# A change to a kernel

A Trainium2 kernel in raw Bass for eight cores. Each change is traced through the code before it is run; then its result is given, and at the end why.

## The inputs

From the reference program:

~~~python
kernel_name = 'mk_seq_preln_d1_jaxref_1024_e77b6c'
~~~

The reference program's inputs, by name, type and shape, before any split over the cores:

~~~text
L0_attn_x: float32 [8, 4096, 1024]
L0_attn_norm_weight: float32 [1024]
L0_attn_w_qkv: float32 [384, 1024]
L0_attn_temperature: float32 [8, 1, 1]
L0_attn_w_out: float32 [1024, 128]
L0_ffn_W_Q: float32 [1024, 1024]
L0_ffn_W_K: float32 [1024, 1024]
L0_ffn_W_O: float32 [1024, 1024]
L0_ffn_W_inv: float32 [1024, 1024]
L0_ffn_V_fwd: float32 [8, 1024, 64]
L0_ffn_W_fwd: float32 [8, 1024, 64]
L0_ffn_U_fwd: float32 [8, 1024, 64]
L0_ffn_b_fwd: float32 [8, 1024]
L0_ffn_V_inv: float32 [8, 1024, 64]
L0_ffn_W_inv_exp: float32 [8, 1024, 64]
L0_ffn_U_inv: float32 [8, 1024, 64]
L0_ffn_b_inv: float32 [8, 1024]
L0_ffn_router_w1: float32 [1024, 1024]
L0_ffn_router_b1: float32 [1024]
L0_ffn_router_w2: float32 [8, 1024]
L0_ffn_router_b2: float32 [8]
L0_ffn_alpha_bi: float32 []
L0_ffn_expert_bias: float32 [8]
~~~

## The kernel

This version passes the check below. Parts that the changes do not touch are left out, as marked.

~~~python
import numpy as np
import concourse.bass as bass
import concourse.mybir as mybir
from concourse.bass_utils import run_bass_kernel_spmd
F32 = mybir.dt.float32
BF16 = mybir.dt.bfloat16
AF = mybir.ActivationFunctionType
ALU = mybir.AluOpType
AX = mybir.AxisListType
D = 1024
T = 4096
NCH = 8
HEADS = 8
KEXP = 8
KR = 512
TILE = 512
NT = T // TILE
EPS_LN = 1e-5
EPS_RMS = 1e-6
def _pack_cm(m):
    r, c = m.shape
    return np.ascontiguousarray(
        m.reshape(r // 128, 128, c).transpose(1, 0, 2).reshape(128, -1))
def _pack_halves(m):
    p = _pack_cm(m).reshape(128, NCH, 2, 512)
    return np.ascontiguousarray(p.transpose(0, 2, 1, 3).reshape(128, -1))
def _tiles(xb):
    return np.ascontiguousarray(
        xb.reshape(NT, TILE, NCH, 128).transpose(0, 3, 2, 1).reshape(NT * 128, NCH * TILE))
def _host_prep(inp):
# ... lines 31 to 58 left out
    for name, key in (("r2b", "router_b2"), ("eb", "expert_bias")):
        col = np.zeros((128, 1), dtype=np.float32)
        col[0:16, 0] = np.tile(g["L0_ffn_" + key].reshape(8), 2)
# ... lines 62 to 87 left out
FOLD = {"UO": 0, "hF": 16, "M": 32, "vF": 48, "hI": 56, "vI": 72, "C": 80, "BF": 88, "BI": 96, "end": 104}
def _pieces():
    order = []
    for t in range(NT):
        order += [("x", t, 0), ("x", t, 1)]
    for q in (0, 2):
        order += [("U", q), ("U", q + 1), ("WOT", q), ("WOT", q + 1)]
    order += [("R1T", q) for q in range(2)]
    order += [("WQ", q) for q in range(4)]
    order += [("R1T", q) for q in range(2, 4)]
    return {p: i for i, p in enumerate(order)}
PIECE = _pieces()
def rch(ap_, c, w=TILE):
    return ap_[:, c * w:(c + 1) * w]
PROJ_AT = [(), (0,), (1, 2), (), (3,), (4, 5), (6, 7), ()]
def _vorder():
    order = []
    for s in range(NT):
        for k in range(NCH):
            if s + 1 < NT:
                order += [(s + 1, "proj", p) for p in PROJ_AT[k]]
        if s >= 1:
            order += [(s - 1, "out", k) for k in range(NCH)]
        for k in range(NCH):
            order += [(s, "yw", k), (s, "xv", k)]
    order += [(NT - 1, "out", k) for k in range(4)]
    return {g: i for i, g in enumerate(order)}
VSLOT = _vorder()
END_BANKS = (0, 1, 2, 7)
def vslot(s, what, k):
    return VSLOT[(s, what, k)]
def build_program():
    nc = bass.Bass("TRN2", target_bir_lowering=False)
    dx = nc.dram_tensor("xT", [NT * 128, NCH * TILE], F32, kind="ExternalInput").ap()
    dout = nc.dram_tensor("outT", [NT * 128, NCH * TILE], F32, kind="ExternalOutput").ap()
    dwts = nc.dram_tensor("wts_by_expert", [NT - 1, 16, TILE], BF16).ap()
# ... lines 124 to 135 left out
    ]:
        dw[name] = nc.dram_tensor(name, shape, F32, kind="ExternalInput").ap()
    def sb(name, shape, dtype):
        return nc.alloc_sbuf_tensor(name, shape, dtype).ap()
# ... lines 140 to 143 left out
    R1Tb = nc.alloc_sbuf_tensor("R1Tb", [128, NCH * D], BF16)
    Bfi = R1Tb.ap()
    R1Tb = R1Tb.ap()
    BF, BI = Bfi[:, 0:NCH * KR], Bfi[:, NCH * KR:2 * NCH * KR]
    UO = sb("UO", [128, NCH * D], BF16)
# ... lines 149 to 155 left out
    m2b = sb("m2b", [128, TILE], F32)
    varb = sb("varb", [128, TILE], F32)
    ssb0 = sb("ssb0", [128, TILE], F32)
# ... lines 159 to 162 left out
    negid = sb("negid", [128, 128], BF16)
    invd = sb("invd", [128, 128], BF16)
# ... lines 165 to 188 left out
    sumM = sb("sumM", [128, 8], F32)
# ... lines 190 to 192 left out
    SBUF_TOP = 229344
    base = (nc._sbuf_addr_for_side("left") + 31) // 32 * 32
    KB = 1024
    def at(name, shape, dtype, off):
        size = int(np.prod(shape[1:])) * mybir.dt.size(dtype)
        assert base + off + size <= SBUF_TOP, (name, base + off + size - SBUF_TOP)
        return nc.alloc_sbuf_tensor_at(name, shape, dtype, offset=base + off).ap()
    Ub = at("Ub", [128, NCH * D], BF16, 0)
    WINTb = at("WINTb", [128, NCH * D], BF16, 0)
    WINb = at("WINb", [128, NCH * D], BF16, 0)
    WOTb = at("WOTb", [128, NCH * D], BF16, 16 * KB)
    Vfb = at("Vfb", [128, NCH * KR], BF16, 16 * KB)
    Wiyb = at("Wiyb", [128, NCH * KR], BF16, 16 * KB)
    Vixb = at("Vixb", [128, NCH * KR], BF16, 24 * KB)
    Wfb = at("Wfb", [128, NCH * KR], BF16, 24 * KB)
    WQb = at("WQb", [128, NCH * D], BF16, 32 * KB)
    WKb = at("WKb", [128, NCH * D], BF16, 32 * KB)
# ... lines 210 to 218 left out
    nsqj = at("nsqj", [128, TILE], BF16, 94 * KB)
    ssb = [ssb0, at("ssb1", [128, TILE], F32, 95 * KB)]
    woutb = at("woutb", [128, D], BF16, 100 * KB)
    simsb = at("simsb", [128, 128], F32, 51 * KB)
    colsb = at("colsb", [128, 128], F32, 52 * KB)
    Ab = at("Ab", [128, 128], BF16, 53 * KB)
    ybuf = [at("ybuf0", [128, NCH * TILE], F32, 64 * KB),
            at("ybuf1", [128, NCH * TILE], F32, 0),
            at("ybuf2", [128, NCH * TILE], F32, 16 * KB)]
    cumS = at("cumS", [128, NCH * TILE], F32, 32 * KB)
    P2 = at("P2", [128, NCH * TILE], BF16, 48 * KB)
    yn = [at("yn0", [128, NCH * TILE], BF16, 88 * KB), at("yn1", [128, NCH * TILE], BF16, 56 * KB)]
    ysq0 = at("ysq0", [128, NCH * TILE], BF16, 80 * KB)
    hsb = [at(f"hsb{i}", [128, TILE], BF16, (80 + i if i < 6 else 94 + i) * KB) for i in range(8)]
    lgsb = at("lgsb", [128, TILE], F32, 46 * KB)
    accM = at("accM", [128, TILE], F32, 86 * KB)
    hiM = at("hiM", [128, TILE], BF16, 96 * KB)
    loM = at("loM", [128, TILE], BF16, 97 * KB)
    hiS = at("hiS", [128, TILE], BF16, 98 * KB)
    loS = at("loS", [128, TILE], BF16, 99 * KB)
    bank = [nc.alloc_psum_tensor(f"pb{i}", [128, 512], F32).ap() for i in range(8)]
    bank16 = [x.bitcast(BF16) for x in bank]
    names = (
        "ld_wqkv0", "ld_wqkv1", "ld_gamma", "ld_temp", "ld_mask", "ld_identf", "ld_r1b", "ld_r2b", "ld_eb",
        "ld_alpha", "ld_alpha16", "ld_nvinv", "ld_identb", "ld_wout", "ld_R2", "ld_sel", "ld_Esel", "ld_bT",
        "ld_WINT", "ld_Vf", "ld_Vix", "ld_WIN", "ld_Wiy",
        "ld_WK", "ld_Wf", "st_in0", "st_in1", "st_in2", "st_in3", "st_in4", "st_in5", "st_cast", "y_in0", "y_in1", "y_in2", "out_st",
        "consts", "wq_gv", "wq_ga", "wq_mean", "wq_c", "a_msq", "a_sq", "a_sqv", "a_m2", "a_var", "a_ln", "a_s",
        "a_qkv", "a_ev", "a_tr", "a_trs", "a_gram", "a_nsq",
        "eth", "n_sum", "n_sqrt", "n_max", "n_rec", "n_scl", "t_rk", "rk_row", "t_col", "colsb",
        "s_scale", "s_mask", "s_max", "s_exp", "s_sum", "s_rec", "s_A", "t_wat", "wat",
        "t_bO", "bO", "bias2", "fold_mm", "fold_a", "fold_v", "proj0", "res0",
        "cast", "sq", "sumM", "sumS", "hiM", "hiS", "splitM", "splitS", "negm", "msq", "negm_sb", "m2",
        "var", "ln", "rstd", "cen", "norm", "h_mm", "gelu", "lg_mm", "lg_ev", "lt", "smax", "ssub", "sexp",
        "ssum", "srec", "snv", "wprod", "wts", "wt", "wfm", "w_out", "w_in", "wmul", "e_mm", "e_ev", "v_mm", "v_ev", "carry",
    )
    S = {n: nc.alloc_semaphore(n) for n in names}
    def tensor_program(e):
        def column_sums(t_bank, lhs, src, done):
            for c in range(NCH):
                i = e.matmul(bank[t_bank], lhs, rch(src, c), start=(c == 0), stop=(c == NCH - 1))
            i.then_inc(done, 1)
        def cast(*piece):
            e.wait_ge(S["st_cast"], PIECE[piece] + 1)
        def a_stats(t, h):
            b = t % 2
            if t >= 2 and h == 0:
                e.wait_ge(S["a_var"], t - 1)
            e.wait_ge(S["a_sq"], 2 * t + h + 1)
            cast("x", t, h)
            for c in range(4 * h, 4 * h + 4):
                if c == 5:
                    e.wait_ge(S["a_sqv"], t + 1)
                e.matmul(bank[b][0:64, :], negid[:, 0:64], rch(x16[t % 3], c), start=(c == 0),
                         stop=(c == NCH - 1), tile_position=(0, 0))
                i = e.matmul(bank[b][64:128, :], invd[:, 0:64], rch(xsq, c), start=(c == 0),
                             stop=(c == NCH - 1), tile_position=(0, 64))
            i.then_inc(S["a_msq"], 1)
        def a_qkv(t, oc, h):
            g = 3 * t + oc
            cast("x", t, h)
            if g >= 4 and h == 0:
                e.wait_ge(S["a_ev"], g - 3)
            for c in range(4 * h, 4 * h + 4):
                if g == 0:
                    e.wait_ge(S["wq_c"], c + 1)
                i = e.matmul(bank[2 + g % 4], wqc[:, c * 384 + oc * 128:c * 384 + (oc + 1) * 128],
                             rch(x16[t % 3], c), start=(c == 0), stop=(c == NCH - 1))
            if h == 1:
                i.then_inc(S["a_qkv"], 1)
        def a_transpose(t):
            e.wait_ge(S["a_ev"], 3 * t + 2)
            if t >= 1:
                e.wait_ge(S["a_trs"], t)
            for k in range(4):
                e.transpose(bank16[6][:, k * 256:k * 256 + 128],
                            qk[t % 2][:, k * 128:(k + 1) * 128], identb)
                i = e.transpose(bank16[6][:, k * 256 + 128:k * 256 + 256],
                                qk[t % 2][:, TILE + k * 128:TILE + (k + 1) * 128], identb)
            i.then_inc(S["a_tr"], 1)
        def a_gram(t):
            e.wait_ge(S["a_trs"], t + 1)
            for k in range(4):
                i = e.matmul(bank[7][:, 0:128], trs[t % 2][:, k * 256:k * 256 + 128],
                             trs[t % 2][:, k * 256 + 128:k * 256 + 256],
                             start=(t == 0 and k == 0), stop=(t == NT - 1 and k == 3))
            i.then_inc(S["a_gram"], 1)
        e.wait_ge(S["consts"], 1)
        for c in range(NCH):
            e.wait_ge(S["wq_gv" if c < 6 else "wq_ga"], c % 6 + 1)
            i = e.matmul(bank[7][:, 0:384], invd, wqc[:, c * 384:(c + 1) * 384], start=(c == 0),
                         stop=(c == NCH - 1))
# ... lines 311 to 336 left out
        a_transpose(NT - 1)
        def fold_group(g, lhs, lw, lo, rhs, rw, ro):
            if g >= 4:
                e.wait_ge(S["fold_a" if g % 2 == 0 else "fold_v"], (g - 4) // 2 + 1)
            for c in range(NCH):
                i = e.matmul(bank[g % 4], lhs[:, c * lw + lo:c * lw + lo + 128],
                             rhs[:, c * rw + ro:c * rw + ro + 512] if rw < D else
                             rhs.rearrange("p (q c n) -> p q c n", q=4, c=NCH)[:, ro // 256:ro // 256 + 2, c, :],
                             start=(c == 0), stop=(c == NCH - 1))
            i.then_inc(S["fold_mm"], 1)
        def fold_wide(name, k0, k1, lhs, rhs):
            for k in range(k0, k1):
                if name == "M":
                    fold_group(FOLD[name] + k, lhs, D, (k % 8) * 128, rhs, D, (k // 8) * 512)
                elif name == "hF":
                    if k in (0, 2, 4, 6):
                        cast("WQ", k // 2)
                    fold_group(FOLD[name] + k, lhs, 256, (k % 8) // 2 * 2048 + (k % 2) * 128, rhs, 512,
                               (k // 8) * 4096)
                elif name == "UO":
                    fold_group(FOLD[name] + k, lhs, 512, (k % 8) // 4 * 4096 + (k % 4) * 128,
                               rhs, 512, (k // 8) * 4096)
                else:
                    fold_group(FOLD[name] + k, lhs, D, (k % 8) * 128, rhs, 512, (k // 8) * 4096)
        def fold_narrow(name, lhs, rhs):
            for k in range(NCH):
                if name == "vF":
                    fold_group(FOLD[name] + k, lhs, 256, k // 2 * 2048 + (k % 2) * 128, rhs, KR, 0)
                else:
                    fold_group(FOLD[name] + k, lhs, D, k * 128, rhs, KR, 0)
        e.wait_ge(S["a_var"], NT)
        cast("WOT", 1)
        fold_wide("UO", 0, 1, Ub, WOTb)
        a_gram(NT - 1)
        fold_wide("UO", 1, 4, Ub, WOTb)
        cast("U", 3)
        fold_wide("UO", 4, 6, Ub, WOTb)
        e.wait_ge(S["n_rec"], 1)
        e.wait_ge(S["ld_identf"], 16)
        e.wait_ge(S["a_ev"], 3 * NT)
        e.transpose(bank[4][0:1, 0:128], rqk[:, 1:2], identf).then_inc(S["t_rk"], 1)
        fold_wide("UO", 6, 8, Ub, WOTb)
        cast("WOT", 3)
        fold_wide("UO", 8, 10, Ub, WOTb)
        e.wait_ge(S["rk_row"], 1)
        e.matmul(bank[5][:, 0:128], ones1F, rkrow, start=True, stop=True).then_inc(S["t_col"], 1)
        fold_wide("UO", 10, 16, Ub, WOTb)
        e.wait_ge(S["ld_bT"], 16)
        e.wait_ge(S["colsb"], 1)
        for half in range(2):
            for c in range(NCH):
                for j in range(4):
                    i = e.matmul(bank[4][32 * j:32 * j + 32, half * 128:(half + 1) * 128],
                                 bTb[:, c * 32:(c + 1) * 32],
                                 WOTb[:, half * 4096 + c * 512 + j * 128:half * 4096 + c * 512 + (j + 1) * 128],
                                 start=(c == 0), stop=(c == NCH - 1), tile_position=(0, 32 * j))
        i.then_inc(S["t_bO"], 1)
        fold_wide("hF", 0, 2, WQb, R1Tb)
        e.wait_ge(S["s_A"], 1)
        e.wait_ge(S["ld_wout"], 16)
        for half in range(2):
            e.matmul(bank[6 + half], Ab, woutb[:, half * 512:(half + 1) * 512], start=True,
                     stop=True).then_inc(S["t_wat"], 1)
        fold_wide("hF", 2, 6, WQb, R1Tb)
        e.wait_ge(S["wat"], 2)
        e.wait_ge(S["bO"], 1)
        for oc in range(NCH):
            if oc >= 2:
                e.wait_ge(S["res0"], oc - 1)
            e.matmul(bank[4 + oc % 2], WATb[:, oc * 128:(oc + 1) * 128], vfm[:, 0:TILE], start=True,
                     stop=True).then_inc(S["proj0"], 1)
            if oc == 2:
                cast("R1T", 3)
            fold_wide("hF", 6 + oc, 7 + oc, WQb, R1Tb)
        fold_wide("hF", 14, 16, WQb, R1Tb)
        e.wait_ge(S["ld_WINT"], 16)
        fold_wide("M", 0, 16, WINTb, WQb)
        e.wait_ge(S["cast"], NCH)
        column_sums(6, negid, yn[0], S["negm"])
        e.wait_ge(S["sq"], NCH)
        column_sums(7, invd, ysq0, S["msq"])
        e.wait_ge(S["ld_Vf"], 16)
        fold_narrow("vF", WQb, Vfb)
        e.wait_ge(S["fold_a"], FOLD["vF"] // 2)
        e.wait_ge(S["fold_v"], FOLD["vF"] // 2)
        fold_wide("hI", 0, 16, Mb, R1Tb)
        e.wait_ge(S["ld_Vix"], 16)
        fold_narrow("vI", Mb, Vixb)
        e.wait_ge(S["ld_WIN"], 16)
        e.wait_ge(S["ld_Wiy"], 16)
        fold_narrow("C", WINb, Wiyb)
        e.wait_ge(S["ld_WK"], 16)
        e.wait_ge(S["ld_Wf"], 16)
        fold_narrow("BF", WKb, Wfb)
        e.wait_ge(S["fold_a"], FOLD["BF"] // 2)
        e.wait_ge(S["fold_v"], FOLD["BF"] // 2)
        fold_narrow("BI", WKb, Cb)
        def v_bank(g):
            if g >= 4:
                e.wait_ge(S["v_ev"], g - 3)
            return 3 + g % 4
        def h_group(s, br, jc):
            n = 16 * s + (8 if br else 0) + jc
            if n >= 2:
                e.wait_ge(S["gelu"], n - 1)
            w = AhI if br else AhF
            for c in range(NCH):
                i = e.matmul(bank[n % 2], w[:, c * D + jc * 128:c * D + (jc + 1) * 128],
                             rch(yn[s % 2], c), start=(c == 0), stop=(c == NCH - 1))
            i.then_inc(S["h_mm"], 1)
        def logits(s, b):
            e.wait_ge(S["gelu"], 16 * s + 4 * b + 4)
            if b == 0 and s >= 1:
                e.wait_ge(S["wfm"], s)
            for j in range(4):
                k = 4 * b + j
                i = e.matmul(bank[2][32 * j:32 * j + 32, :], rch(R2b, k, 32), hsb[k % 8],
                             start=(b == 0), stop=(b == 3), tile_position=(0, 32 * j))
            i.then_inc(S["lg_mm"], 1)
        def proj(s, oc):
            k = v_bank(vslot(s, "proj", oc))
            e.matmul(bank[k], WATb[:, oc * 128:(oc + 1) * 128], vfm[:, s * TILE:(s + 1) * TILE],
                     start=True, stop=True).then_inc(S["v_mm"], 1)
        def mean(s):
            e.wait_ge(S["splitM"], s)
            e.wait_ge(S["var"], s)
            e.matmul(bank[7], negid, hiM, start=True, stop=False)
            e.matmul(bank[7], negid, loM, start=False, stop=True).then_inc(S["negm"], 1)
        def squares(s):
            e.wait_ge(S["splitS"], s)
            e.wait_ge(S["negm_sb"], s)
            e.matmul(bank[7], invd, hiS, start=True, stop=False)
            e.matmul(bank[7], invd, loS, start=False, stop=True).then_inc(S["msq"], 1)
        def branch_mm(s, what, kc):
            k = v_bank(vslot(s, what, kc))
            wide = (BF, BI) if what == "yw" else (AvF, AvI)
            w = wide[kc // 4]
            for c in range(NCH):
                i = e.matmul(bank[k], w[:, c * KR + (kc % 4) * 128:c * KR + (kc % 4 + 1) * 128],
                             rch(yn[s % 2], c), start=(c == 0), stop=(c == NCH - 1))
            i.then_inc(S["v_mm"], 1)
        def end_bank(g):
            if g >= 4:
                e.wait_ge(S["e_ev"], g - 3)
            return bank[END_BANKS[g % 4]]
        def end_spread(i):
            for j in range(4):
                e.matmul(end_bank(4 * i + j), Eselb[32 * j:32 * j + 32, i * 128:(i + 1) * 128],
                         wfm[32 * j:32 * j + 32, :], start=True, stop=True,
                         tile_position=(32 * j, 0)).then_inc(S["e_mm"], 1)
        def end_out(dst, dc, k0, k1, start, stop):
            for kc in range(k0, k1):
                if dc == 0:
                    e.wait_ge(S["e_ev"], kc + 1)
                i = e.matmul(dst, UO[:, kc * D + dc * 128:kc * D + (dc + 1) * 128], rch(P2, kc),
                             start=(start and kc == k0), stop=(stop and kc == k1 - 1))
            return i
        def end_bias(dst, dc, start, stop):
            j = dc % 4
            return e.matmul(dst, bO[32 * j:32 * j + 32, (dc // 4) * 128:(dc // 4 + 1) * 128],
                            wfm[32 * j:32 * j + 32, :], start=start, stop=stop, tile_position=(32 * j, 0))
        def out_group(s, dc):
            k = v_bank(vslot(s, "out", dc))
            for kc in range(NCH):
                if dc == 0:
                    e.wait_ge(S["wmul"], NCH * s + kc + 1)
                e.matmul(bank[k], UO[:, kc * D + dc * 128:kc * D + (dc + 1) * 128], rch(P2, kc),
                         start=(kc == 0), stop=False)
        def out_bias(s, i):
            for j in range(4):
                k = 3 + vslot(s, "out", 4 * i + j) % 4
                e.matmul(bank[k], bO[32 * j:32 * j + 32, i * 128:(i + 1) * 128], wfm[32 * j:32 * j + 32, :],
                         start=False, stop=True, tile_position=(32 * j, 0)).then_inc(S["v_mm"], 1)
        def logits_by_token(s):
            e.wait_ge(S["lg_ev"], s + 1)
            for k in range(4):
                i = e.matmul(bank[2][:, k * 16:(k + 1) * 16], lgsb[:, k * 128:(k + 1) * 128], selS,
                             start=True, stop=True)
            i.then_inc(S["lt"], 1)
        def weights_by_expert(s):
            e.wait_ge(S["wts"], s + 1)
            for k in range(4):
                i = e.transpose(bank16[2][:, k * 128:(k + 1) * 128],
                                wts4[:, k * 128:(k + 1) * 128], identb)
            i.then_inc(S["wt"], 1)
# ... lines 522 to 524 left out
        for s in range(NT):
            more, last = s + 1 < NT, s + 1 == NT
            e.wait_ge(S["norm"], NCH * (s + 1))
            for jc in range(NCH):
                if s == 0 and jc < 2:
                    e.wait_ge(S["fold_a" if jc == 0 else "fold_v"], FOLD["end"] // 2 - 1)
                h_group(s, 0, jc)
                if s == 0 and jc == 1:
                    e.wait_ge(S["fold_a"], FOLD["end"] // 2)
                    e.wait_ge(S["fold_v"], FOLD["end"] // 2)
                if more:
                    for k in PROJ_AT[jc]:
# ... lines 537 to 553 left out
            for kc in range(NCH):
# ... lines 555 to 562 left out
                if last and kc == 5:
                    e.wait_ge(S["wfm"], NT)
                    e.wait_ge(S["gelu"], 16 * NT)
                    e.wait_ge(S["var"], NT)
                    end_spread(0)
        end_spread(1)
# ... lines 569 to 572 left out
        for dc in range(4):
            end_bias(bank[3 + vslot(NT - 1, "out", dc) % 4], dc, False, True).then_inc(S["v_mm"], 1)
        for dc in range(4, 8):
            end_bias(end_bank(4 + dc), dc, True, False)
        for dc in range(4, 8):
            end_out(bank[END_BANKS[dc % 4]], dc, 0, 8, False, True).then_inc(S["e_mm"], 1)
    def vector_program(e):
        for ap_, val in ((negid, -1.0 / 1024.0), (invd, 1.0 / 1024.0), (ones1F, 1.0), (onesCol, 1.0),
# ... lines 581 to 583 left out
        def a_sq_tail(t):
            part = slice(5 * TILE, NCH * TILE)
            if t == 0:
                e.wait_ge(S["st_in1"], 16)
                e.tensor_mul(xsq[:, part], stage[1][:, 512:2048], stage[1][:, 512:2048]).then_inc(S["a_sqv"], 1)
                return
            e.wait_ge(S["st_cast"], PIECE[("x", t, 1)] + 1)
            e.wait_ge(S["a_msq"], 2 * t)
            e.tensor_mul(xsq[:, part], x16[t % 3][:, part], x16[t % 3][:, part]).then_inc(S["a_sqv"], 1)
        e.wait_ge(S["ld_gamma"], 16)
        e.wait_ge(S["ld_wqkv0"], 16)
# ... lines 595 to 604 left out
        def a_var(t):
            e.wait_ge(S["a_msq"], 2 * t + 2)
            e.wait_ge(S["a_m2"], t + 1)
            if t >= 1:
                e.wait_ge(S["a_ln"], t)
            e.tensor_sub(varb[64:128, :], bank[t % 2][64:128, :], m2b[64:128, :]).then_inc(S["a_var"], 1)
        def a_qkv(t):
            e.wait_ge(S["a_s"], 2 * (t + 1))
            for oc in range(3):
                g = 3 * t + oc
                e.wait_ge(S["a_qkv"], g + 1)
                if oc < 2 and t >= 2:
                    e.wait_ge(S["a_tr"], t - 1)
                    e.wait_ge(S["a_nsq"], 2 * (t - 2) + oc + 1)
                dst = vfm[:, t * TILE:(t + 1) * TILE] if oc == 2 else rch(qk[t % 2], oc)
                e.tensor_mul(dst, bank[2 + g % 4], ssb[t % 2]).then_inc(S["a_ev"], 1)
        def a_trs(t):
            e.wait_ge(S["a_tr"], t + 1)
            if t >= 2:
                e.wait_ge(S["a_gram"], t - 1)
            e.tensor_copy(trs[t % 2], bank16[6]).then_inc(S["a_trs"], 1)
# ... lines 626 to 638 left out
            a_qkv(t)
        a_trs(NT - 1)
        def fold_ev(g):
            e.wait_ge(S["fold_mm"], g + 1)
            if g < FOLD["hF"] and g % 8 >= 4:
                e.wait_ge(S["ld_alpha"], 16)
                e.tensor_scalar_mul(fold_dst(g), bank[g % 4], alphaS).then_inc(S["fold_v"], 1)
            else:
                e.tensor_copy(fold_dst(g), bank[g % 4]).then_inc(S["fold_v"], 1)
        e.wait_ge(S["a_nsq"], 2 * NT)
        e.reduce_sum(sqn, nqk.rearrange("p (s t) -> p s t", s=2), AX.X).then_inc(S["n_sum"], 1)
        e.wait_ge(S["n_sqrt"], 1)
        e.tensor_scalar_max(rqk, rqk, 1e-12).then_inc(S["n_max"], 1)
        e.wait_ge(S["n_max"], 1)
        e.reciprocal(rqk, rqk).then_inc(S["n_rec"], 1)
        e.wait_ge(S["n_rec"], 1)
        e.wait_ge(S["eth"], 1)
        e.tensor_mul(sclq, rqk[:, 0:1], ethS).then_inc(S["n_scl"], 1)
        for g in (1, 3, 5, 7, 9):
            fold_ev(g)
        e.wait_ge(S["colsb"], 1)
        e.wait_ge(S["n_scl"], 1)
# ... lines 661 to 666 left out
        e.wait_ge(S["s_mask"], 1)
        e.reduce_max(smx1, simsb, AX.X, negate=True).then_inc(S["s_max"], 1)
        fold_ev(11)
        e.wait_ge(S["s_exp"], 1)
        e.reduce_sum(smx2, simsb, AX.X).then_inc(S["s_sum"], 1)
        e.wait_ge(S["s_sum"], 1)
        e.reciprocal(smx2, smx2).then_inc(S["s_rec"], 1)
# ... lines 674 to 677 left out
        for half in range(2):
            e.wait_ge(S["t_wat"], half + 1)
            e.tensor_copy(WATb[:, half * 512:(half + 1) * 512],
                          bank[6 + half]).then_inc(S["wat"], 1)
        e.wait_ge(S["ld_r2b"], 16)
        e.wait_ge(S["ld_eb"], 16)
        e.tensor_add(bias2, r2bS, ebS).then_inc(S["bias2"], 1)
        fold_ev(19)
        fold_ev(21)
        e.wait_ge(S["y_in0"], 16)
        for oc in range(NCH):
            e.wait_ge(S["proj0"], oc + 1)
            e.tensor_add(rch(ybuf[0], oc), rch(ybuf[0], oc), bank[4 + oc % 2]).then_inc(S["res0"], 1)
            if oc % 2 == 1:
                fold_ev(22 + oc)
        for g in range(31, 49, 2):
            fold_ev(g)
        e.wait_ge(S["msq"], 1)
        e.wait_ge(S["m2"], 1)
        e.tensor_sub(varb, bank[7], m2b).then_inc(S["var"], 1)
        def centre(s, c):
            e.tensor_add(rch(yn[s % 2], c), rch(ybuf[s % 3], c), bank[6]).then_inc(S["cen"], 1)
        def normalise(s, c):
            e.wait_ge(S["cen"], NCH * s + c + 1)
            e.tensor_mul(rch(yn[s % 2], c), rch(yn[s % 2], c), ssb0).then_inc(S["norm"], 1)
        for c in range(NCH):
            fold_ev(49 + 2 * c)
            centre(0, c)
        e.wait_ge(S["rstd"], 1)
        for c in range(NCH):
            fold_ev(65 + 2 * c)
            normalise(0, c)
        for g in range(81, FOLD["end"], 2):
            fold_ev(g)
        def residual(s, oc):
            g = vslot(s, "proj", oc)
            e.wait_ge(S["v_mm"], g + 1)
            y = rch(ybuf[s % 3], oc)
            e.tensor_add(y, y, bank[3 + g % 4]).then_inc(S["v_ev"], 1)
        def scan(s, kc):
            g = vslot(s, "yw", kc)
            n = NCH * s + kc
            e.wait_ge(S["v_mm"], g + 1)
# ... lines 721 to 723 left out
            e.tensor_tensor_scan(rch(cumS, kc), onesCol.broadcast_to([128, TILE]), bank[3 + g % 4],
                                 carry[:, kc:kc + 1] if s > 0 else 0.0, ALU.mult,
                                 ALU.add).then_inc(S["v_ev"], 1)
            e.wait_ge(S["v_ev"], g + 1)
            e.tensor_copy(carry[:, kc:kc + 1],
                          rch(cumS, kc)[:, TILE - 1:TILE]).then_inc(S["carry"], 1)
        def product(s, kc):
            g = vslot(s, "xv", kc)
            e.wait_ge(S["v_mm"], g + 1)
            e.wait_ge(S["carry"], NCH * s + kc + 1)
            e.tensor_mul(rch(cumS, kc), rch(cumS, kc), bank[3 + g % 4]).then_inc(S["v_ev"], 1)
        def weighted(s, kc):
            e.wait_ge(S["w_in"], 32 * (s + 1))
            e.wait_ge(S["v_ev"], vslot(s, "xv", kc) + 1)
            e.tensor_mul(rch(P2, kc), rch(cumS, kc), rch(P2, kc)).then_inc(S["wmul"], 1)
        def end_weighted(kc):
            e.wait_ge(S["e_mm"], kc + 1)
            e.wait_ge(S["v_ev"], vslot(NT - 1, "xv", kc) + 1)
            e.tensor_mul(rch(P2, kc), rch(cumS, kc), bank[END_BANKS[kc % 4]]).then_inc(S["e_ev"], 1)
        w8 = wts.rearrange("p (g e) -> p g e", e=8)
        def softmax_front(s):
            src = bank[2][:, 0:64].rearrange("p (g e) -> p g e", e=8)
            e.wait_ge(S["lt"], s + 1)
            e.reduce_max(smxM, src, AX.X, negate=True).then_inc(S["smax"], 1)
            e.wait_ge(S["smax"], s + 1)
            e.tensor_add(w8, src, smxM.unsqueeze(2).broadcast_to([128, 8, 8])).then_inc(S["ssub"], 1)
        def softmax_back(s):
            e.wait_ge(S["sexp"], s + 1)
            e.reduce_sum(sumM, w8, AX.X).then_inc(S["ssum"], 1)
            e.wait_ge(S["ssum"], s + 1)
            e.reciprocal(sumM, sumM).then_inc(S["srec"], 1)
            e.wait_ge(S["srec"], s + 1)
            e.tensor_mul(smxQ, nvinvS[:, s * 8:(s + 1) * 8], sumM).then_inc(S["snv"], 1)
            e.wait_ge(S["snv"], s + 1)
            e.tensor_mul(w8, w8, smxQ.unsqueeze(2).broadcast_to([128, 8, 8])).then_inc(S["wprod"], 1)
            e.wait_ge(S["wprod"], s + 1)
            e.wait_ge(S["wt"], s)
            e.tensor_copy(wts4.rearrange("p (k c e) -> p k c e", k=4, c=4)[:, :, :, 0:16],
                          wts.rearrange("p (k e) -> p k e", k=4).unsqueeze(2).broadcast_to(
                              [128, 4, 4, 16])).then_inc(S["wts"], 1)
        def add_squares(s, half):
            e.wait_ge(S["sq"], NCH * (s + 1))
            e.wait_ge(S["ln"], s)
            part = slice(half * 256, (half + 1) * 256)
            e.reduce_sum(varb[:, part], yn[s % 2].rearrange("p (c t) -> p t c", c=NCH)[:, part, :],
                         AX.X).then_inc(S["sumS"], 1)
        def split_squares(s):
            e.wait_ge(S["sumS"], 2 * s)
            e.wait_ge(S["msq"], s)
            e.tensor_copy(hiS, varb).then_inc(S["hiS"], 1)
            e.wait_ge(S["hiS"], s)
            e.tensor_sub(loS, varb, hiS).then_inc(S["splitS"], 1)
        def variance(s):
            e.wait_ge(S["msq"], s + 1)
            e.wait_ge(S["m2"], s + 1)
            e.wait_ge(S["splitS"], s)
            e.tensor_sub(varb, bank[7], m2b).then_inc(S["var"], 1)
        def output(s, dc):
            g = vslot(s, "out", dc)
            e.wait_ge(S["v_mm"], g + 1)
            y = rch(ybuf[s % 3], dc)
            e.tensor_add(y, y, bank[3 + g % 4]).then_inc(S["v_ev"], 1)
        e.wait_ge(S["ld_nvinv"], 16)
        e.wait_ge(S["bias2"], 1)
        for s in range(NT):
            more, last = s + 1 < NT, s + 1 == NT
# ... lines 790 to 827 left out
    def fold_dst(g):
        for name, dst, wide in (("BI", BI, False), ("BF", BF, False), ("C", Cb, False),
                                ("vI", AvI, False), ("hI", AhI, True), ("vF", AvF, False),
                                ("M", Mb, True), ("hF", AhF, True), ("UO", UO, True)):
            if g >= FOLD[name]:
                k = g - FOLD[name]
                return rch(dst, 2 * (k % 8) + k // 8 if wide else k)
    def scalar_program(e):
        def a_sq(t, h):
            part = slice(h * 2048, 2048 + h * 512)
            if t == 0:
                e.wait_ge(S[f"st_in{h}"], 16)
                e.activation(xsq[:, part], stage[h][:, 0:2048 - h * 1536], AF.Square).then_inc(S["a_sq"], 1)
                return
            e.wait_ge(S["st_cast"], PIECE[("x", t, h)] + 1)
            e.wait_ge(S["a_msq"], 2 * (t - 1) + h + 1)
            e.activation(xsq[:, part], x16[t % 3][:, part], AF.Square).then_inc(S["a_sq"], 1)
        def a_mean_square(t):
            e.wait_ge(S["a_msq"], 2 * t + 2)
            if t >= 1:
                e.wait_ge(S["a_s"], 2 * t)
            e.activation(m2b[64:128, :], bank[t % 2][0:64, :], AF.Square).then_inc(S["a_m2"], 1)
        def a_scale(t):
            e.wait_ge(S["a_var"], t + 1)
            e.activation(m2b[64:128, :], varb[64:128, :], AF.Ln, bias=epsA[64:128, :],
                         scale=1.0 + EPS_RMS).then_inc(S["a_ln"], 1)
            e.wait_ge(S["a_ln"], t + 1)
            if t >= 2:
                e.wait_ge(S["a_ev"], 3 * (t - 1))
            for rows in (slice(64, 128), slice(0, 64)):
                e.activation(ssb[t % 2][rows, :], m2b[64:128, :], AF.Exp, scale=-0.5).then_inc(S["a_s"], 1)
        def a_norm(t, side):
            e.wait_ge(S["a_ev"], 3 * t + side + 1)
            if t + side >= 1:
                e.wait_ge(S["a_nsq"], 2 * t + side)
            e.activation(nsqj, rch(qk[t % 2], side), AF.Square,
                         accum_out=nqk[:, side * NT + t:side * NT + t + 1]).then_inc(S["a_nsq"], 1)
# ... lines 865 to 890 left out
        a_norm(NT - 1, 1)
        def fold_ev(g):
            e.wait_ge(S["fold_mm"], g + 1)
            if g < FOLD["hF"] and g % 8 >= 4:
                e.wait_ge(S["ld_alpha"], 16)
                e.activation(fold_dst(g), bank[g % 4], AF.Copy, scale=alphaS).then_inc(S["fold_a"], 1)
            else:
                e.copy(fold_dst(g), bank[g % 4]).then_inc(S["fold_a"], 1)
        e.wait_ge(S["n_sum"], 1)
        e.activation(rqk, sqn, AF.Sqrt).then_inc(S["n_sqrt"], 1)
# ... lines 901 to 903 left out
        e.wait_ge(S["t_rk"], 1)
        e.copy(rkrow, bank[4][0:1, 0:128]).then_inc(S["rk_row"], 1)
        for g in (6, 8):
            fold_ev(g)
        e.wait_ge(S["t_col"], 1)
        e.copy(colsb, bank[5][:, 0:128]).then_inc(S["colsb"], 1)
        fold_ev(10)
        e.wait_ge(S["s_max"], 1)
        e.activation(simsb, simsb, AF.Exp, bias=smx1).then_inc(S["s_exp"], 1)
        for g in (12, 14):
            fold_ev(g)
        e.wait_ge(S["ld_alpha16"], 16)
        e.wait_ge(S["t_bO"], 1)
        e.activation(bO, bank[4][:, 0:256], AF.Copy, scale=alpha16).then_inc(S["bO"], 1)
        for g in range(16, 30, 2):
            fold_ev(g)
        for c in range(NCH):
            fold_ev(30 + 2 * c)
            e.wait_ge(S["res0"], c + 1)
            e.copy(rch(yn[0], c), rch(ybuf[0], c)).then_inc(S["cast"], 1)
            e.activation(rch(ysq0, c), rch(ybuf[0], c), AF.Square).then_inc(S["sq"], 1)
        fold_ev(46)
        def mean_square(s):
            e.wait_ge(S["negm"], s + 1)
            e.activation(m2b, bank[6 if s == 0 else 7], AF.Square).then_inc(S["m2"], 1)
        def scale(s):
            e.wait_ge(S["var"], s + 1)
            e.activation(m2b, varb, AF.Ln, bias=epsB).then_inc(S["ln"], 1)
            e.wait_ge(S["ln"], s + 1)
            e.wait_ge(S["norm"], NCH * s)
            e.activation(ssb0, m2b, AF.Exp, scale=-0.5).then_inc(S["rstd"], 1)
        mean_square(0)
        fold_ev(48)
        scale(0)
        e.activation(tabS, onesCol, AF.Gelu)
        for g in range(50, FOLD["end"], 2):
            fold_ev(g)
        def gelu(s, k):
            n = 16 * s + k
            e.wait_ge(S["h_mm"], n + 1)
            if n >= 8:
                e.wait_ge(S["lg_mm"], (n - 8) // 4 + 1)
            e.activation(hsb[n % 8], bank[n % 2], AF.Gelu,
                         bias=r1bS[:, k % 8:k % 8 + 1]).then_inc(S["gelu"], 1)
        def square(s, c):
            e.wait_ge(S["v_ev"], vslot(s, "proj", c) + 1)
            e.activation(rch(yn[s % 2], c), rch(ybuf[s % 3], c), AF.Square).then_inc(S["sq"], 1)
        e.wait_ge(S["ld_r1b"], 16)
        for s in range(NT):
            more = s + 1 < NT
            for jc in range(NCH):
                gelu(s, jc)
                if more and jc >= 1:
                    for k in PROJ_AT[jc - 1]:
                        square(s + 1, k)
            for jc in range(NCH):
                gelu(s, 8 + jc)
                if more and jc == 3:
                    mean_square(s + 1)
                    e.activation(accM, bank[7], AF.Copy).then_inc(S["negm_sb"], 1)
            if more:
                scale(s + 1)
            e.wait_ge(S["ssub"], s + 1)
            e.activation(wts, wts, AF.Exp).then_inc(S["sexp"], 1)
            e.wait_ge(S["wt"], s + 1)
            e.copy(wfm, bank16[2][:, 0:TILE]).then_inc(S["wfm"], 1)
            if more:
                e.activation(tabS, onesCol, AF.Gelu)
    def sync_program(e):
        def stage_in(src, *piece):
            n = PIECE[piece]
            if n >= 6:
                e.wait_ge(S["st_cast"], n - 5)
            if n in (6, 7):
                e.wait_ge(S["a_sq"], n - 5)
            if n == 7:
                e.wait_ge(S["a_sqv"], 1)
            e.dma_start(out=stage[n % 6], in_=src).then_inc(S[f"st_in{n % 6}"], 16)
        def x_load(t):
            for h in range(2):
                stage_in(dx[t * 128:(t + 1) * 128, h * 2048:(h + 1) * 2048], "x", t, h)
        def weight_load(name, q):
            stage_in(dw[name][:, q * 2048:(q + 1) * 2048], name, q)
# ... lines 987 to 1008 left out
        for q in range(2, 4):
            weight_load("R1T", q)
        def load(s):
            e.dma_start(out=ybuf[s % 3], in_=dx[s * 128:(s + 1) * 128, :]).then_inc(S[f"y_in{s % 3}"], 16)
        e.wait_ge(S["a_qkv"], 3 * NT)
        e.wait_ge(S["a_msq"], 2 * NT)
        load(0)
        e.wait_ge(S["fold_mm"], FOLD["BF"])
        load(1)
        e.wait_ge(S["fold_mm"], FOLD["BI"])
        load(2)
        for s in range(NT - 1):
# ... lines 1021 to 1023 left out
            if s >= 1:
                e.wait_ge(S["v_mm"], vslot(s - 1, "out", NCH - 1) + 1)
            for h in range(2):
                src = dwts[s].rearrange("(k h) t -> h k t", h=2)[h]
                e.dma_start(out=P2[64 * h:64 * h + 64, :].rearrange("p (k t) -> p k t", k=NCH),
                            in_=src.unsqueeze(0).broadcast_to([64, NCH, TILE])).then_inc(S["w_in"], 16)
            for q in range(4):
                e.wait_ge(S["v_ev"], vslot(s, "out", 2 * q + 1) + 1)
                e.dma_start(out=dout[s * 128:(s + 1) * 128, q * 1024:(q + 1) * 1024],
                            in_=ybuf[s % 3][:, q * 1024:(q + 1) * 1024]).then_inc(S["out_st"], 16)
            if s + 3 < NT:
                e.wait_ge(S["out_st"], 64 * (s + 1))
                load(s + 3)
        s = NT - 1
        for dc in range(NCH):
            if dc < 4:
                e.wait_ge(S["v_ev"], vslot(s, "out", dc) + 1)
            else:
                e.wait_ge(S["e_ev"], dc + 5)
            e.dma_start(out=dout[s * 128:(s + 1) * 128, dc * TILE:(dc + 1) * TILE],
                        in_=rch(ybuf[s % 3], dc)).then_inc(S["out_st"], 16)
        e.wait_ge(S["out_st"], 64 * (NT - 1) + 16 * NCH)
    def gpsimd_program(e):
        def load(dst, name, key):
            e.dma_start(out=dst, in_=dw[name]).then_inc(S[key], 16)
        def stage_out(dst, *piece):
            n = PIECE[piece]
            e.wait_ge(S[f"st_in{n % 6}"], 16 * (n // 6 + 1))
            e.tensor_copy(dst, stage[n % 6]).then_inc(S["st_cast"], 1)
        def x_cast(t):
            if t >= 3:
                e.wait_ge(S["a_qkv"], 3 * (t - 2))
                e.wait_ge(S["a_sq"], 2 * (t - 2))
            for h in range(2):
                stage_out(x16[t % 3][:, h * 2048:(h + 1) * 2048], "x", t, h)
        def weight_cast(dst, name, q):
            stage_out(dst[:, q * 2048:(q + 1) * 2048], name, q)
# ... lines 1061 to 1071 left out
                weight_cast(dst, name, q)
                weight_cast(dst, name, q + 1)
        for q in range(2):
            weight_cast(R1Tb, "R1T", q)
        e.wait_ge(S["wq_c"], NCH)
        for q in range(4):
            weight_cast(WQb, "WQ", q)
        for q in range(2, 4):
            weight_cast(R1Tb, "R1T", q)
        e.wait_ge(S["t_bO"], 1)
        load(WINTb, "WINT", "ld_WINT")
        load(Vfb, "Vf", "ld_Vf")
        load(Vixb, "Vix", "ld_Vix")
        e.wait_ge(S["fold_mm"], FOLD["vF"])
        load(WINb, "WIN", "ld_WIN")
        e.wait_ge(S["fold_mm"], FOLD["hI"])
        load(Wiyb, "Wiy", "ld_Wiy")
        load(WKb, "WK", "ld_WK")
        e.wait_ge(S["fold_mm"], FOLD["C"])
        load(Wfb, "Wf", "ld_Wf")
        for s in range(1, NT):
            y, out = ybuf[s % 3], yn[s % 2]
            for c in range(1, NCH):
                e.wait_ge(S["v_ev"], vslot(s, "proj", c) + 1)
                if c == 1:
                    e.wait_ge(S["cen"], NCH * s)
                    e.tensor_add(accM, rch(y, 0), rch(y, 1)).then_inc(S["sumM"], 1)
                else:
                    e.wait_ge(S["sumM"], 7 * (s - 1) + c - 1)
                    e.tensor_add(accM, accM, rch(y, c)).then_inc(S["sumM"], 1)
            e.wait_ge(S["sumM"], 7 * s)
            e.wait_ge(S["negm"], s)
            e.tensor_copy(hiM, accM).then_inc(S["hiM"], 1)
            e.wait_ge(S["hiM"], s)
            e.tensor_sub(loM, accM, hiM).then_inc(S["splitM"], 1)
            e.wait_ge(S["negm_sb"], s)
            e.wait_ge(S["splitS"], s)
            for c in range(NCH):
                e.tensor_add(rch(out, c), rch(y, c), accM).then_inc(S["cen"], 1)
            e.wait_ge(S["rstd"], s + 1)
            for c in range(NCH):
                e.wait_ge(S["cen"], NCH * s + c + 1)
                e.tensor_mul(rch(out, c), rch(out, c), ssb0).then_inc(S["norm"], 1)
    with nc.Block() as block:
        block.tensor(tensor_program)
        block.vector(vector_program)
        block.scalar(scalar_program)
        block.sync(sync_program)
        block.gpsimd(gpsimd_program)
    return nc
def kernel(**inputs):
    xs, w = _host_prep(inputs)
    nc = build_program()
# ... lines 1125 to 1136 left out
~~~

## The check

Each version is built for the chip and then run in the instruction-level simulator with its race detector on. The run must end, and the outputs must be finite and agree with the reference within bounds. A version can fail by a data race, a semaphore race, a deadlock, NaN or inf, wrong values, a read of memory that it has not written, or a refusal by the build. The simulator fills memory that was never written with NaN and refuses most reads of bytes that still belong to an earlier tile.

## Change 1, to the kernel above

~~~diff
--- before.py
+++ after.py
@@ -228,7 +228,6 @@
     cumS = at("cumS", [128, NCH * TILE], F32, 32 * KB)
     P2 = at("P2", [128, NCH * TILE], BF16, 48 * KB)
     yn = [at("yn0", [128, NCH * TILE], BF16, 88 * KB), at("yn1", [128, NCH * TILE], BF16, 56 * KB)]
-    ysq0 = at("ysq0", [128, NCH * TILE], BF16, 80 * KB)
     hsb = [at(f"hsb{i}", [128, TILE], BF16, (80 + i if i < 6 else 94 + i) * KB) for i in range(8)]
     lgsb = at("lgsb", [128, TILE], F32, 46 * KB)
     accM = at("accM", [128, TILE], F32, 86 * KB)
@@ -248,16 +247,12 @@
         "eth", "n_sum", "n_sqrt", "n_max", "n_rec", "n_scl", "t_rk", "rk_row", "t_col", "colsb",
         "s_scale", "s_mask", "s_max", "s_exp", "s_sum", "s_rec", "s_A", "t_wat", "wat",
         "t_bO", "bO", "bias2", "fold_mm", "fold_a", "fold_v", "proj0", "res0",
-        "cast", "sq", "sumM", "sumS", "hiM", "hiS", "splitM", "splitS", "negm", "msq", "negm_sb", "m2",
+        "sq", "sumM", "sumS", "hiM", "hiS", "splitM", "splitS", "negm", "msq", "negm_sb", "m2",
         "var", "ln", "rstd", "cen", "norm", "h_mm", "gelu", "lg_mm", "lg_ev", "lt", "smax", "ssub", "sexp",
         "ssum", "srec", "snv", "wprod", "wts", "wt", "wfm", "w_out", "w_in", "wmul", "e_mm", "e_ev", "v_mm", "v_ev", "carry",
     )
     S = {n: nc.alloc_semaphore(n) for n in names}
     def tensor_program(e):
-        def column_sums(t_bank, lhs, src, done):
-            for c in range(NCH):
-                i = e.matmul(bank[t_bank], lhs, rch(src, c), start=(c == 0), stop=(c == NCH - 1))
-            i.then_inc(done, 1)
         def cast(*piece):
             e.wait_ge(S["st_cast"], PIECE[piece] + 1)
         def a_stats(t, h):
@@ -364,6 +359,17 @@
                     fold_group(FOLD[name] + k, lhs, 256, k // 2 * 2048 + (k % 2) * 128, rhs, KR, 0)
                 else:
                     fold_group(FOLD[name] + k, lhs, D, k * 128, rhs, KR, 0)
+        def mean(s):
+            e.wait_ge(S["splitM"], s + 1)
+            if s >= 1:
+                e.wait_ge(S["var"], s)
+            e.matmul(bank[7], negid, hiM, start=True, stop=False)
+            e.matmul(bank[7], negid, loM, start=False, stop=True).then_inc(S["negm"], 1)
+        def squares(s):
+            e.wait_ge(S["splitS"], s + 1)
+            e.wait_ge(S["negm_sb"], s + 1)
+            e.matmul(bank[7], invd, hiS, start=True, stop=False)
+            e.matmul(bank[7], invd, loS, start=False, stop=True).then_inc(S["msq"], 1)
         e.wait_ge(S["a_var"], NT)
         cast("WOT", 1)
         fold_wide("UO", 0, 1, Ub, WOTb)
@@ -411,12 +417,10 @@
         fold_wide("hF", 14, 16, WQb, R1Tb)
         e.wait_ge(S["ld_WINT"], 16)
         fold_wide("M", 0, 16, WINTb, WQb)
-        e.wait_ge(S["cast"], NCH)
-        column_sums(6, negid, yn[0], S["negm"])
-        e.wait_ge(S["sq"], NCH)
-        column_sums(7, invd, ysq0, S["msq"])
+        mean(0)
         e.wait_ge(S["ld_Vf"], 16)
         fold_narrow("vF", WQb, Vfb)
+        squares(0)
         e.wait_ge(S["fold_a"], FOLD["vF"] // 2)
         e.wait_ge(S["fold_v"], FOLD["vF"] // 2)
         fold_wide("hI", 0, 16, Mb, R1Tb)
@@ -457,16 +461,6 @@
             k = v_bank(vslot(s, "proj", oc))
             e.matmul(bank[k], WATb[:, oc * 128:(oc + 1) * 128], vfm[:, s * TILE:(s + 1) * TILE],
                      start=True, stop=True).then_inc(S["v_mm"], 1)
-        def mean(s):
-            e.wait_ge(S["splitM"], s)
-            e.wait_ge(S["var"], s)
-            e.matmul(bank[7], negid, hiM, start=True, stop=False)
-            e.matmul(bank[7], negid, loM, start=False, stop=True).then_inc(S["negm"], 1)
-        def squares(s):
-            e.wait_ge(S["splitS"], s)
-            e.wait_ge(S["negm_sb"], s)
-            e.matmul(bank[7], invd, hiS, start=True, stop=False)
-            e.matmul(bank[7], invd, loS, start=False, stop=True).then_inc(S["msq"], 1)
         def branch_mm(s, what, kc):
             k = v_bank(vslot(s, what, kc))
             wide = (BF, BI) if what == "yw" else (AvF, AvI)
@@ -645,6 +639,25 @@
                 e.tensor_scalar_mul(fold_dst(g), bank[g % 4], alphaS).then_inc(S["fold_v"], 1)
             else:
                 e.tensor_copy(fold_dst(g), bank[g % 4]).then_inc(S["fold_v"], 1)
+        def add_squares(s, half):
+            e.wait_ge(S["sq"], NCH * (s + 1))
+            if s >= 1:
+                e.wait_ge(S["ln"], s)
+            part = slice(half * 256, (half + 1) * 256)
+            e.reduce_sum(varb[:, part], yn[s % 2].rearrange("p (c t) -> p t c", c=NCH)[:, part, :],
+                         AX.X).then_inc(S["sumS"], 1)
+        def split_squares(s):
+            e.wait_ge(S["sumS"], 2 * (s + 1))
+            if s >= 1:
+                e.wait_ge(S["msq"], s)
+            e.tensor_copy(hiS, varb).then_inc(S["hiS"], 1)
+            e.wait_ge(S["hiS"], s + 1)
+            e.tensor_sub(loS, varb, hiS).then_inc(S["splitS"], 1)
+        def variance(s):
+            e.wait_ge(S["msq"], s + 1)
+            e.wait_ge(S["m2"], s + 1)
+            e.wait_ge(S["splitS"], s + 1)
+            e.tensor_sub(varb, bank[7], m2b).then_inc(S["var"], 1)
         e.wait_ge(S["a_nsq"], 2 * NT)
         e.reduce_sum(sqn, nqk.rearrange("p (s t) -> p s t", s=2), AX.X).then_inc(S["n_sum"], 1)
         e.wait_ge(S["n_sqrt"], 1)
@@ -692,22 +705,15 @@
                 fold_ev(22 + oc)
         for g in range(31, 49, 2):
             fold_ev(g)
-        e.wait_ge(S["msq"], 1)
-        e.wait_ge(S["m2"], 1)
-        e.tensor_sub(varb, bank[7], m2b).then_inc(S["var"], 1)
-        def centre(s, c):
-            e.tensor_add(rch(yn[s % 2], c), rch(ybuf[s % 3], c), bank[6]).then_inc(S["cen"], 1)
-        def normalise(s, c):
-            e.wait_ge(S["cen"], NCH * s + c + 1)
-            e.tensor_mul(rch(yn[s % 2], c), rch(yn[s % 2], c), ssb0).then_inc(S["norm"], 1)
-        for c in range(NCH):
-            fold_ev(49 + 2 * c)
-            centre(0, c)
-        e.wait_ge(S["rstd"], 1)
-        for c in range(NCH):
-            fold_ev(65 + 2 * c)
-            normalise(0, c)
-        for g in range(81, FOLD["end"], 2):
+        add_squares(0, 0)
+        fold_ev(49)
+        fold_ev(51)
+        add_squares(0, 1)
+        split_squares(0)
+        for g in range(53, 61, 2):
+            fold_ev(g)
+        variance(0)
+        for g in range(61, FOLD["end"], 2):
             fold_ev(g)
         def residual(s, oc):
             g = vslot(s, "proj", oc)
@@ -761,23 +767,6 @@
             e.tensor_copy(wts4.rearrange("p (k c e) -> p k c e", k=4, c=4)[:, :, :, 0:16],
                           wts.rearrange("p (k e) -> p k e", k=4).unsqueeze(2).broadcast_to(
                               [128, 4, 4, 16])).then_inc(S["wts"], 1)
-        def add_squares(s, half):
-            e.wait_ge(S["sq"], NCH * (s + 1))
-            e.wait_ge(S["ln"], s)
-            part = slice(half * 256, (half + 1) * 256)
-            e.reduce_sum(varb[:, part], yn[s % 2].rearrange("p (c t) -> p t c", c=NCH)[:, part, :],
-                         AX.X).then_inc(S["sumS"], 1)
-        def split_squares(s):
-            e.wait_ge(S["sumS"], 2 * s)
-            e.wait_ge(S["msq"], s)
-            e.tensor_copy(hiS, varb).then_inc(S["hiS"], 1)
-            e.wait_ge(S["hiS"], s)
-            e.tensor_sub(loS, varb, hiS).then_inc(S["splitS"], 1)
-        def variance(s):
-            e.wait_ge(S["msq"], s + 1)
-            e.wait_ge(S["m2"], s + 1)
-            e.wait_ge(S["splitS"], s)
-            e.tensor_sub(varb, bank[7], m2b).then_inc(S["var"], 1)
         def output(s, dc):
             g = vslot(s, "out", dc)
             e.wait_ge(S["v_mm"], g + 1)
@@ -920,23 +909,25 @@
         for c in range(NCH):
             fold_ev(30 + 2 * c)
             e.wait_ge(S["res0"], c + 1)
-            e.copy(rch(yn[0], c), rch(ybuf[0], c)).then_inc(S["cast"], 1)
-            e.activation(rch(ysq0, c), rch(ybuf[0], c), AF.Square).then_inc(S["sq"], 1)
+            e.activation(rch(yn[0], c), rch(ybuf[0], c), AF.Square).then_inc(S["sq"], 1)
         fold_ev(46)
         def mean_square(s):
             e.wait_ge(S["negm"], s + 1)
-            e.activation(m2b, bank[6 if s == 0 else 7], AF.Square).then_inc(S["m2"], 1)
+            e.activation(m2b, bank[7], AF.Square).then_inc(S["m2"], 1)
+            e.activation(accM, bank[7], AF.Copy).then_inc(S["negm_sb"], 1)
         def scale(s):
             e.wait_ge(S["var"], s + 1)
             e.activation(m2b, varb, AF.Ln, bias=epsB).then_inc(S["ln"], 1)
             e.wait_ge(S["ln"], s + 1)
-            e.wait_ge(S["norm"], NCH * s)
+            if s >= 1:
+                e.wait_ge(S["norm"], NCH * s)
             e.activation(ssb0, m2b, AF.Exp, scale=-0.5).then_inc(S["rstd"], 1)
         mean_square(0)
-        fold_ev(48)
+        for g in range(48, 62, 2):
+            fold_ev(g)
         scale(0)
         e.activation(tabS, onesCol, AF.Gelu)
-        for g in range(50, FOLD["end"], 2):
+        for g in range(62, FOLD["end"], 2):
             fold_ev(g)
         def gelu(s, k):
             n = 16 * s + k
@@ -960,7 +951,6 @@
                 gelu(s, 8 + jc)
                 if more and jc == 3:
                     mean_square(s + 1)
-                    e.activation(accM, bank[7], AF.Copy).then_inc(S["negm_sb"], 1)
             if more:
                 scale(s + 1)
             e.wait_ge(S["ssub"], s + 1)
@@ -1078,40 +1068,53 @@
             weight_cast(WQb, "WQ", q)
         for q in range(2, 4):
             weight_cast(R1Tb, "R1T", q)
-        e.wait_ge(S["t_bO"], 1)
-        load(WINTb, "WINT", "ld_WINT")
-        load(Vfb, "Vf", "ld_Vf")
-        load(Vixb, "Vix", "ld_Vix")
-        e.wait_ge(S["fold_mm"], FOLD["vF"])
-        load(WINb, "WIN", "ld_WIN")
-        e.wait_ge(S["fold_mm"], FOLD["hI"])
-        load(Wiyb, "Wiy", "ld_Wiy")
-        load(WKb, "WK", "ld_WK")
-        e.wait_ge(S["fold_mm"], FOLD["C"])
-        load(Wfb, "Wf", "ld_Wf")
-        for s in range(1, NT):
-            y, out = ybuf[s % 3], yn[s % 2]
+        def sum_chunks(s):
+            y = ybuf[s % 3]
             for c in range(1, NCH):
-                e.wait_ge(S["v_ev"], vslot(s, "proj", c) + 1)
+                if s == 0:
+                    e.wait_ge(S["res0"], c + 1)
+                else:
+                    e.wait_ge(S["v_ev"], vslot(s, "proj", c) + 1)
                 if c == 1:
-                    e.wait_ge(S["cen"], NCH * s)
+                    if s >= 1:
+                        e.wait_ge(S["cen"], NCH * s)
                     e.tensor_add(accM, rch(y, 0), rch(y, 1)).then_inc(S["sumM"], 1)
                 else:
-                    e.wait_ge(S["sumM"], 7 * (s - 1) + c - 1)
+                    e.wait_ge(S["sumM"], 7 * s + c - 1)
                     e.tensor_add(accM, accM, rch(y, c)).then_inc(S["sumM"], 1)
-            e.wait_ge(S["sumM"], 7 * s)
-            e.wait_ge(S["negm"], s)
+            e.wait_ge(S["sumM"], 7 * (s + 1))
+            if s >= 1:
+                e.wait_ge(S["negm"], s)
             e.tensor_copy(hiM, accM).then_inc(S["hiM"], 1)
-            e.wait_ge(S["hiM"], s)
+            e.wait_ge(S["hiM"], s + 1)
             e.tensor_sub(loM, accM, hiM).then_inc(S["splitM"], 1)
-            e.wait_ge(S["negm_sb"], s)
-            e.wait_ge(S["splitS"], s)
+        def normalise(s):
+            y, out = ybuf[s % 3], yn[s % 2]
+            e.wait_ge(S["negm"], s + 1)
+            e.wait_ge(S["negm_sb"], s + 1)
+            e.wait_ge(S["splitS"], s + 1)
             for c in range(NCH):
                 e.tensor_add(rch(out, c), rch(y, c), accM).then_inc(S["cen"], 1)
             e.wait_ge(S["rstd"], s + 1)
             for c in range(NCH):
                 e.wait_ge(S["cen"], NCH * s + c + 1)
                 e.tensor_mul(rch(out, c), rch(out, c), ssb0).then_inc(S["norm"], 1)
+        e.wait_ge(S["t_bO"], 1)
+        load(WINTb, "WINT", "ld_WINT")
+        load(Vfb, "Vf", "ld_Vf")
+        load(Vixb, "Vix", "ld_Vix")
+        sum_chunks(0)
+        e.wait_ge(S["fold_mm"], FOLD["vF"])
+        load(WINb, "WIN", "ld_WIN")
+        e.wait_ge(S["fold_mm"], FOLD["hI"])
+        load(Wiyb, "Wiy", "ld_Wiy")
+        load(WKb, "WK", "ld_WK")
+        normalise(0)
+        e.wait_ge(S["fold_mm"], FOLD["C"])
+        load(Wfb, "Wf", "ld_Wf")
+        for s in range(1, NT):
+            sum_chunks(s)
+            normalise(s)
     with nc.Block() as block:
         block.tensor(tensor_program)
         block.vector(vector_program)
~~~

### Trace

1. Hunks in order.
- Allocations: `ysq0` (80–88 KB) goes.
- Names: semaphore `cast` goes.
- Tensor: `column_sums` goes. `mean`/`squares` move before the folds, with counts shifted from s to s+1; `mean(0)` follows M and `squares(0)` follows vF, both on bank 7.
- Vector: `add_squares`/`split_squares`/`variance` move up with shifted counts. Tile 0 runs them among folds 47–61. `centre`/`normalise` and their bank 6 read go.
- Scalar: squares for tile 0 go into `yn[0]`; `mean_square` always reads bank 7 and also writes `accM`; folds 48–60 precede `scale(0)`.
- GpSimd: `sum_chunks` and `normalise` now cover s=0, placed among the weight loads.

2. Counts. `sum_chunks(0)` gives `sumM` 1..7. Chunk c waits `7 * s + c - 1`: c=2 needs 1, c=7 needs 6. The end waits 7. For s=1, c=2 needs 8 and the end needs 14. For s=7, the end needs 56. `hiM`, `splitM`, `negm`, `negm_sb`, `hiS`, `splitS` and `msq` rise once per tile from tile 0, so s+1 is the right value. `sumS` rises twice: `2 * (s + 1)`. `var` previously rose once for tile 0 as well, so the final `var` >= NT is still met. `cen` and `norm` gain 8 per tile, now from one engine only. No count is off.

3. Do `accM` and the hi/lo buffers overwrite live bytes when used this early? `accM` is 86–88 KB, inside the old `ysq0`, whose chunk 6 was written at `res0` >= 7. The new first write waits `e.wait_ge(S["res0"], c + 1)` with c=1, so 2. `res0` comes from Vector after `proj0`, which Tensor issues after `a_gram(NT - 1)`, and matmuls finish in program order by the Trainium skill's TensorE page. Vector also waited `a_nsq` >= 2*NT before. Phase A reads through Tensor, Vector and Scalar's norm are therefore over.
`hiM` at 96 KB overlaps `ssb1` (95–97 KB), whose last read is Vector's `a_qkv(7)`. Tensor waits `a_ev` >= 3*NT before its later work, hence before `proj0`. The others occupy 97–100 KB; `woutb` starts at 100. Lines 210–218 are left out, so their buffers at 97–100 cannot be checked. `hsb` 0–5 end at 86 KB and 6–7 start at 100, so neither meets `accM` or hi/lo.

4. Reads in `sum_chunks(0)`: chunks 0 and 1 at `res0` 2, chunk 7 at 8. Each was written by `tensor_add(...).then_inc(S["res0"], 1)`. The accumulation waits on its own preceding `sumM`, and `loM` waits `hiM`, so no Pool instruction relies on queue order for a dependent read. The GpSimd operands are all SBUF: `accM`, not bank 7, feeds the centring. That respects the PSUM rule.

5. Bank 7 for tile 0. Earlier occupants include the second WAT matmul, read by Vector; Tensor waited `wat` >= 2. `mean(0)` waits `splitM` >= 1 and writes with `start=True`. Scalar waits `negm` >= 1, reads it for `m2b`, then for `accM`, and increments `negm_sb` last. `squares(0)` waits `negm_sb` >= 1 before overwriting, which covers both reads. `variance(0)` waits `msq` >= 1. `mean(1)` waits `var` >= 1. Could the Scalar and Vector reads collide? `msq` follows `negm_sb`, so no.

6. `accM` has two writers. Scalar's copy follows `negm`, after `splitM`, after GpSimd's last read for `loM`. `normalise(0)` waits `negm_sb`. `sum_chunks(1)` rewrites `accM` only at `cen` >= 8. The chain is closed in both directions.

7. `yn[0]` holds squares first, then the centred values. Scalar writes squares at `res0` c+1; Vector waits `sq` >= 8 and reduces both halves. GpSimd overwrites after `splitS` >= 1, which follows the `sumS` >= 2 wait. Without the removed `cast` copies, does anything still read `yn[0]` as data before then? The old reader was `column_sums`, removed; the next, after GpSimd's own `normalise(0)`, is `h_group` at `norm` >= 8. `varb` was last read in phase A by Ln, and Vector waited on `a_s`, after `a_ln`. `split_squares` reads end before `variance` through `splitS`; `add_squares(1)` waits `ln` >= 1.

8. Deadlock question, Tensor against evacuators. M ends at fold 47. `mean(0)` needs GpSimd, which needs only `t_bO` and `res0` 8, both earlier. Scalar passes `fold_ev(46)` and waits on `negm`, needing no fold beyond 47. In vF, fold 53 needs `fold_v` >= 25; evacuations 1..47 give 24 and 49 gives the 25th. Fold 55 needs 26, given by 51. Both precede Vector's split. Thus vF issues through 55, and `squares(0)` waits on `splitS`, which then needs only `sq` 8; Scalar gave that after fold 44. Even folds: 54 needs `fold_a` 26, given by 50, after `mean_square(0)`. No cycle here.

9. hI: fold 57 needs 27 (53) and 59 needs 28 (55); Vector evacuates 53–59 and then waits `msq`, already issued before hI. Scalar evacuates up to 60 and waits `var`. Fold 60 needs `fold_a` 29, given by 56. Fold 61 needs `fold_v` 29, given by 57; fold 63 needs 30, given by 59. `scale(0)` therefore proceeds. The fold lists stay complete: Vector 49, 51, 53–59, 61–103; Scalar 46, 48–60, 62–102.

10. GpSimd against the loads. WIN waits 56 folds; Wiy and WK also wait `FOLD["hI"]`=56, all before `normalise(0)`. `normalise(0)` needs `rstd`, reachable by step 9. Tensor's vI needs Vix, issued before `sum_chunks(0)`; C needs WIN and Wiy, issued; BF needs Wf, issued after `normalise(0)`. Nothing in `normalise(0)` needs fold 80 or later. It terminates. Load overlaps keep their fold waits.

11. Scalar `scale(0)` writes `ssb0`, last used in phase A by Vector before `res0`. `scale(1)` waits `norm` >= 8, GpSimd's last read of `ssb0`. `m2b` is read by Vector before `var`, which `scale(0)` awaits; its exp waits `ln`.

12. Values. `negid` times hi plus lo gives minus the mean on every partition; `y + accM` centres. The squares go through bf16 as in later tiles, are summed over chunks in fp32 and split in two. The mean square minus `m2b` is the variance. Finite and consistent.

13. Left-out lines (parts of Tensor's and Vector's main loops) call the moved functions with arguments that cannot be seen; the shifted counts match calls with s+1. The riskiest new access is the early write of `accM` over old phase A bytes, closed by `e.wait_ge(S["res0"], c + 1)`. No fault follows from the printed code, so the forecast is a pass.

Verdict before the run: it passes the check (chance of passing: 85 in 100).

### Result

The version passed the check. It also gave the right result on a Trainium2 chip.

## Why change 1 passed

A near version deadlocked:

~~~text
DeadlockException: Deadlock detected!
simulate(): machine quiescent with 5 timeline(s) still parked — deadlock:
  Core 0: PL waits for PE, PE waits for PL.
  Core 0: PL is stuck at I-7959 (EventSemaphore, just before kernel.py:1038): fold_mm (Sem176) is 48 and must be >= 56. PE I-1216 (Matmult, kernel.py:337) would add 1, but comes 12 instructions after I-1204, where PE is stuck; 55 more instructions would add to it.
  Core 0: PE is stuck at I-1204 (EventSemaphore, just before kernel.py:366): splitM (Sem186) is 0 and must be >= 1. PL I-7987 (TensorTensor, kernel.py:1101) would add 1, but comes 28 instructions after I-7959, where PL is stuck; 7 more instructions would add to it.
[cut]
~~~

From that version to this one:

~~~diff
--- before.py
+++ after.py
@@ -1069,17 +1069,6 @@
         for q in range(2, 4):
             weight_cast(R1Tb, "R1T", q)
-        e.wait_ge(S["t_bO"], 1)
-        load(WINTb, "WINT", "ld_WINT")
-        load(Vfb, "Vf", "ld_Vf")
-        load(Vixb, "Vix", "ld_Vix")
-        e.wait_ge(S["fold_mm"], FOLD["vF"])
-        load(WINb, "WIN", "ld_WIN")
-        e.wait_ge(S["fold_mm"], FOLD["hI"])
-        load(Wiyb, "Wiy", "ld_Wiy")
-        load(WKb, "WK", "ld_WK")
-        e.wait_ge(S["fold_mm"], FOLD["C"])
-        load(Wfb, "Wf", "ld_Wf")
-        for s in range(NT):
-            y, out = ybuf[s % 3], yn[s % 2]
+        def sum_chunks(s):
+            y = ybuf[s % 3]
             for c in range(1, NCH):
                 if s == 0:
@@ -1100,4 +1089,6 @@
             e.wait_ge(S["hiM"], s + 1)
             e.tensor_sub(loM, accM, hiM).then_inc(S["splitM"], 1)
+        def normalise(s):
+            y, out = ybuf[s % 3], yn[s % 2]
             e.wait_ge(S["negm"], s + 1)
             e.wait_ge(S["negm_sb"], s + 1)
@@ -1109,4 +1100,20 @@
                 e.wait_ge(S["cen"], NCH * s + c + 1)
                 e.tensor_mul(rch(out, c), rch(out, c), ssb0).then_inc(S["norm"], 1)
+        e.wait_ge(S["t_bO"], 1)
+        load(WINTb, "WINT", "ld_WINT")
+        load(Vfb, "Vf", "ld_Vf")
+        load(Vixb, "Vix", "ld_Vix")
+        sum_chunks(0)
+        e.wait_ge(S["fold_mm"], FOLD["vF"])
+        load(WINb, "WIN", "ld_WIN")
+        e.wait_ge(S["fold_mm"], FOLD["hI"])
+        load(Wiyb, "Wiy", "ld_Wiy")
+        load(WKb, "WK", "ld_WK")
+        normalise(0)
+        e.wait_ge(S["fold_mm"], FOLD["C"])
+        load(Wfb, "Wf", "ld_Wf")
+        for s in range(1, NT):
+            sum_chunks(s)
+            normalise(s)
     with nc.Block() as block:
         block.tensor(tensor_program)
~~~

The likeliest break was a cycle between GpSimd and Tensor. `mean(0)` waits `splitM` >= 1 before Tensor issues fold 48. That increment comes from `sum_chunks(0)` on GpSimd, whose program also waits on Tensor's `fold_mm`.

The call `sum_chunks(0)` keeps it right: it stands after the `Vix` load and before `e.wait_ge(S["fold_mm"], FOLD["vF"])`. At that point it needs only `t_bO` and `res0` up to 8, all produced before `mean(0)`. `normalise(0)` follows the `FOLD["hI"]` wait (56) and precedes the `FOLD["C"]` wait (80). Its `rstd` needs `squares(0)`, which follows vF, and Scalar's folds up to 60.

The near version ran all the load waits first and its loop over every tile afterwards. `FOLD["vF"]` = 48 was met by M, but `FOLD["hI"]` = 56 needs vF's eight folds, which lie behind `mean(0)`. The message names exactly this pair: PL stuck with `fold_mm` 48 of 56, PE stuck with `splitM` 0 of 1, the `splitM` increment 28 instructions behind PL's stop.

The deciding rule, that a wait holds everything behind it in its engine's program, comes from the code's order and the message.

The trace in hindsight. The forecast was right. Step 8 decided it: `mean(0)` needs GpSimd, "which needs only `t_bO` and `res0` 8, both earlier". Steps 9 and 10 carried the ordering on to `rstd` and to the `FOLD["C"]` wait.

Step 10 is false in "WIN waits 56 folds": WIN waits `FOLD["vF"]` = 48; the wait of 56 stands before Wiy and WK. The order around `normalise(0)` survives this.

Steps 3 and 13 left doubts on unprinted lines: the buffers of lines 210–218 and the main-loop calls. For this version the check's pass and the right chip result settle them as far as those runs reach; the near version's chip behaviour is not run.

To carry over. When work that another engine awaits moves onto a queue that also holds waits on that engine, check that the producing part stands before every wait whose count lies behind the consumer, and split the work if its later part must come after.
